# A change to a kernel

A Trainium2 kernel in raw Bass. Each change is traced through the code before it is run; then its result is given, and at the end why.

## The inputs

The reference program's inputs, by name, type and shape:

~~~text
L0_attn_x: float32 [8, 512, 256]
L0_attn_Wqkv: float32 [256, 768]
L0_attn_Wo: float32 [256, 256]
L0_attn_bo: float32 [256]
L0_ffn_ln1_w: float32 [256]
L0_ffn_ln1_b: float32 [256]
L0_ffn_w_qkv: float32 [256, 768]
L0_ffn_w_proj: float32 [256, 256]
L0_ffn_ln2_w: float32 [256]
L0_ffn_ln2_b: float32 [256]
L0_ffn_gate_w: float32 [256, 8]
L0_ffn_gate_b: float32 [8]
L0_ffn_w1: float32 [8, 256, 1024]
L0_ffn_w2: float32 [8, 1024, 256]
~~~

## The kernel

This version passes the check below. Parts that the changes do not touch are left out, as marked.

~~~python
from contextlib import ExitStack
import numpy as np
import concourse.bass as bass
from concourse import mybir
FP32 = mybir.dt.float32
BF16 = mybir.dt.bfloat16
I32 = mybir.dt.int32
U32 = mybir.dt.uint32
ALU = mybir.AluOpType
ACT = mybir.ActivationFunctionType
AX = mybir.AxisListType
BATCH, T, D, H = 8, 512, 256, 16
HD = D // H
P = 128
TT = T // P
KD = D // P
HALF = HD // 2
E = 8
HEADS_AT_ONCE = 4
GROUPS = H // HEADS_AT_ONCE
QUADS = GROUPS * TT
CHUNKS = QUADS * HEADS_AT_ONCE
VW = 32
VS = HD + 1
Q_SLOTS = (0, 1, 2, 0, 1, 0)
K_SLOTS = (0, 0, 0, 1, 1, 2)
STACK = HD * len(Q_SLOTS)
ROW_STEP = 2 * len(Q_SLOTS)
NEG = 3
STACK_DMAS = 2 * len(Q_SLOTS)
F = 4 * D
KF = F // P
TILES = BATCH * T // P + E - 1
LOG_P = P.bit_length() - 1
EPS = 1e-5
SCALE = 1.0 / HD ** 0.5
ROOM = BATCH * T
ROW = 2 * D + 1
ROUTE_STEPS = 10
SPLIT_STEPS = 7
MAX_LEAD = 6
ROWS_AHEAD = 6
EARLY = ROWS_AHEAD
LATE = TILES - EARLY
PROBS = 4
LAST_A = BATCH - 1
LAST = 2 * BATCH - 1
STAGES = 2 * BATCH + 2
PROJECTED = (
    dict(qA=(0, 3), qB=(1, 2), kA=(2, 3), kB=(3, 3), sq=(3, 3), aq=(4, 3), nq=(6, 0), sk=(6, 1),
         uq=(7, 1), ak=(7, 2), hq=(7, 2), lq=(8, 0), nk=(8, 2), uk=(9, 2), hk=(9, 3), lk=(10, 1),
         V0=(12, 0), V1=(14, 0)),
    dict(T0=(-2, 2), T1=(-1, 2), qA=(0, 0), qB=(1, 3), mq=(3, 0), kA=(3, 3), kB=(5, 3),
         mk=(7, 0), V0=(8, 3), V1=(10, 3), NG0=(14, 1)))
ATTENDED = (
    dict(TO0=(7, 3), TO1=(11, 3), TO2=(15, 3)),
    dict(NG1=(2, 2), NG2=(6, 0), TO0=(7, 3), NG3=(10, 1), TO1=(11, 0), TO2=(15, 3)))
FINISHED = (
    dict(TO3=(2, 3), TP0=(4, 0), TP1=(6, 3), WO0=(9, 3), WO1=(10, 2), R1=(11, 1), N10=(12, 0),
         N11=(12, 2), R2=(13, 1), N20=(14, 0), N21=(14, 2)),
    dict(TO3=(2, 0), TP0=(3, 2), WO0=(4, 3), TP1=(5, 1), M0=(5, 2), WO1=(7, 0), R2=(7, 1),
         N20=(8, 0), M1=(8, 0), HT0=(9, 3), N21=(10, 0), GT0=(11, 3), HT1=(13, 0), GT1=(13, 3),
         RT=(15, 0)))
PE_LAG = ({}, {})
ACT_LAG = (dict(other=1),
           dict(T1=0, qA=3, qB=3, kA=6, mq=6, kB=5, mk=3, V0=5, V1=6, NG1=0, TP0=2, R2=3,
            HT1=0, other=1))
DVE_LAG = (dict(other=0),
           dict(qA=3, qB=6, kA=6, kB=6, TO0=4, TO1=1, TO2=6, N20=2, N21=3, GT0=3, GT1=2,
            RT=1, M0=5, M1=1, other=0))
POOL_LAG = (dict(other=0), dict(mq=1, other=0))
SP_LAG = (dict(other=0), dict(mk=3, other=0))
COPY_AFTER = (1, 2)
PROJ_BANK = ("T0", "T1", "qA", "qB", "kA", "kB", "nq", "nk", "V0", "V1")
OUT_BANK = ("TO", "TP", "WO", "HT", "GT", "RT", "NG")
PARTS_OF = (("qA", "qB"), ("kA", "kB"))
def second(b):
    return b >= BATCH
def batches(n):
    there = lambda b: b if 0 <= b < 2 * BATCH else None
    return there(n), there(n - 1), there(n - 2)
def tasks(n, q, j, lag):
    now, found = CHUNKS * n + HEADS_AT_ONCE * q + j, []
    for stage in (n - 1, n, n + 1):
        projected, attended, finished = batches(stage)
        for b, places in ((finished, FINISHED), (attended, ATTENDED), (projected, PROJECTED)):
            if b is not None and (b, places) != (LAST, FINISHED):
                late = lag[second(b)]
                found += [(name, b) for name, (quad, chunk) in places[second(b)].items()
                          if CHUNKS * stage + HEADS_AT_ONCE * quad + chunk
                          + late.get(name, late.get("other", 0)) == now]
    return found
class Ring:
    def __init__(self, name, banks, sem):
        self.banks, self.uses = banks, {}
        self.used = [0] * len(banks)
        self.filled = sem(f"{name}_filled")
        self.drained = [sem(f"{name}_drained{i}") for i in range(len(banks))]
    def add(self, b, use, i):
        self.uses[b, use] = (len(self.uses) + 1, i, self.used[i])
        self.used[i] += 1
    def bank(self, b, use):
        return self.banks[self.uses[b, use][1]]
    def drain_sem(self, b, use):
        return self.drained[self.uses[b, use][1]]
    def free(self, b, use):
        _, i, before = self.uses[b, use]
        return self.drained[i], before
    def full(self, b, use):
        return self.filled, self.uses[b, use][0]
    def empty(self, b, use):
        _, i, before = self.uses[b, use]
        return self.drained[i], before + 1
def wait(eng, sem, value):
    if value > 0:
        eng.wait_ge(sem, value)
def program(nc, x, x_t, w_qkv1, w_o1, b_o, ln_t, w_qkv2, w_o2, gate_w, gate_b,
            w1, w2, cos_t, sin_t, head_sum, ident, route_consts, ones_pairs, out):
    ctx = ExitStack()
    with ctx:
        def sb(name, shape, dt=FP32):
            return ctx.enter_context(nc.sbuf_tensor(name, shape, dt))
        sems = {}
        def sem(name):
            if name not in sems:
                sems[name] = ctx.enter_context(nc.semaphore(name))
            return sems[name]
        def dram(name, shape, dt=FP32):
            return nc.dram_tensor(name, shape, dt).ap()
        x1_dram = dram("x1_dram", [BATCH, T, D])
        h1_dram = dram("h1_dram", [BATCH, T, D])
        rows_dram = dram("rows_dram", [E * ROOM + P, ROW])
        out_rows = out.rearrange("b t d -> (b t) d")
        psum = [ctx.enter_context(nc.psum_tensor(f"bank{i}", [P, T], FP32)) for i in range(8)]
        ident_sb = sb("ident_sb", [P, P])
        ident_bf = sb("ident_bf", [P, P], BF16)
        head_sum_sb = sb("head_sum_sb", [P, P])
        cos_sb = sb("cos_sb", [P, T])
        sin_sb = sb("sin_sb", [P, T])
        wqkv_sb = sb("wqkv_sb", [P, 2, KD, 3 * D])
        wo_sb = sb("wo_sb", [P, 2, KD, D])
        rows_sb = sb("rows_sb", [P, D])
        o_space = sb("o_space", [P, 2, D])
        ln_sb = sb("ln_sb", [P, 2, 2, KD])
        gate_w_sb = sb("gate_w_sb", [P, KD, E])
        gate_b_sb = sb("gate_b_sb", [P, E])
        eps_sb = sb("eps_sb", [P, 2])
        logits = sb("logits", [P, TT, E])
        def carve(space, pieces):
            at, got = 0, []
            for dims, shape, dt in pieces:
                n = int(np.prod(list(shape.values()))) * (1 if dt == FP32 else 2) // (
                    1 if dt == FP32 else 4)
                piece = space[:, at:at + n]
                if dt != FP32:
                    piece = piece.bitcast(dt)
                got.append(piece.rearrange(f"p ({dims}) -> p {dims}", **shape))
                at += n
            assert at <= space.shape[1], (at, space.shape)
            return got
        w1_space = sb("w1_space", [P, E * KD * F])
        w2_space = sb("w2_space", [P, E * KF * D])
        work_space = sb("work_space", [P, 8710])
        q_stack, k_stack = carve(w1_space, [("s h t", dict(s=2, h=H, t=T), BF16)] * 2)
        probs, oT, v_aug, onT = carve(w2_space, [
            ("s j t", dict(s=PROBS, j=HEADS_AT_ONCE, t=T), FP32),
            ("a t", dict(a=1, t=T), FP32),
            ("s n", dict(s=2, n=TT * H * VS + VW - VS), FP32),
            ("u t k c", dict(u=2, t=2, k=KD, c=P), FP32)])
        turned_late = [space[:, :].rearrange("p (t k c) -> p t k c", t=2, k=KD)
                       for space in (cos_sb, sin_sb)]
        oT = oT[:, 0, :]
        trig, rest = carve(w2_space[:, (E - 2) * KF * D:], [
            ("n t", dict(n=4, t=T), FP32), ("a c t", dict(a=2, c=2, t=T), FP32)])
        x_space, xT, sq, rs, parts = carve(work_space, [
            ("a n", dict(a=1, n=TT * D), FP32), ("k t", dict(k=KD, t=T), FP32),
            ("c t", dict(c=2, t=T), FP32), ("a t", dict(a=1, t=T), FP32),
            ("a n c t", dict(a=2, n=3, c=2, t=T), BF16)])
        (res_sb,) = carve(work_space[:, 8710 - TT * D:], [("t d", dict(t=TT, d=D), FP32)])
        rs = rs[:, 0, :]
        x_sb = x_space[:, 0, :].rearrange("p (t d) -> p t d", t=TT)
        xT_of_x = x_space[:, 0, :].rearrange("p (k t) -> p k t", k=KD)
        (w1_sb,) = carve(w1_space, [("e k f", dict(e=E, k=KD, f=F), FP32)])
        (w2_sb,) = carve(w2_space, [("e k d", dict(e=E, k=KF, d=D), FP32)])
        w1_odd, z_sb = carve(wqkv_sb[:, :, :, :].rearrange("p a k n -> p (a k n)"), [
            ("k f", dict(k=KD, f=F), FP32), ("s d", dict(s=2, d=D), FP32)])
        w1_even, rows_in, xsT, hidT, by_tile = carve(work_space, [
            ("k f", dict(k=KD, f=F), FP32), ("s d", dict(s=ROWS_AHEAD, d=ROW), FP32),
            ("s k t", dict(s=2, k=KD, t=P), FP32), ("s k t", dict(s=2, k=KF, t=P), FP32),
            ("n t e", dict(n=3, t=LATE, e=E), FP32)])
        w1_tile = (w1_odd, w1_even)
        o_sb = o_space
        past, began, row_at = (by_tile[0:1, n, :, :] for n in range(3))
        route_c = sb("route_c", [P, P + E + (E + 1) + TILES + TT + 1])
        at = np.cumsum([P, E, E + 1, TILES, TT, 1])
        rank_c, room_c, tile_c, tok_c, pad_c = (
            route_c[:, lo:hi] for lo, hi in zip(at[:-1].tolist(), at[1:].tolist()))
        ones_sb = sb("ones_sb", [P, max(TILES, E)])
        ones_bf = sb("ones_bf", [P, P], BF16)
        earlier_bf = sb("earlier_bf", [P, P], BF16)
        top = sb("top", [P, TT])
        first_best = sb("first_best", [P, TT, E])
        one_hot = sb("one_hot", [P, TT + 1, E], BF16)
        slot3 = sb("slot3", [P, TT, E])
        next_row = sb("next_row", [P, E + 1])
        token = sb("token", [P, TT])
        slot_f = sb("slot_f", [P, TT])
        slot_u = sb("slot_u", [P, TT], U32)
        counts = sb("counts", [1, E])
        counts_i = sb("counts_i", [1, E], I32)
        n_tiles = sb("n_tiles", [1, E])
        tile_end = sb("tile_end", [1, E])
        tile_start = sb("tile_start", [1, E])
        tile_e_f = sb("tile_e_f", [1, TILES])
        tile_at = sb("tile_at", [1, TILES])
        tile_expert = sb("tile_expert", [1, TILES], I32)
        tile_row = sb("tile_row", [1, TILES], I32)
        by_early = sb("by_early", [1, 3, EARLY, E])
# ... lines 219 to 250 left out
        on = sb("on", [P, TT, D])
# ... lines 252 to 261 left out
        w_in = sem("w_in")
        trig_in = sem("trig_in")
        consts_in = sem("consts_in")
        ident_ready = sem("ident_ready")
# ... lines 266 to 296 left out
        N_FIRST, N_LATER, N_CONST_OPS = 5, 10, 3
        st_banks, mx_banks, pv_bank = psum[0:4], (psum[3], psum[7]), psum[6]
        p_ring = Ring("proj", [psum[i] for i in (4, 0, 1, 2, 3, 5, 6, 7)], sem)
        o_ring = Ring("out", [psum[5], psum[7]], sem)
        mx_ring = Ring("max", mx_banks, sem)
        for n in range(-1, STAGES):
            for q in range(QUADS):
                for j in range(HEADS_AT_ONCE):
                    for name, b in tasks(n, q, j, PE_LAG):
                        if name in PROJ_BANK:
                            p_ring.add(b, name, 0 if b else len(p_ring.uses))
                        elif name[:2] in OUT_BANK:
                            o_ring.add(b, name, len(o_ring.uses) % 2 if n <= LAST_A else 0)
# ... lines 310 to 313 left out
            for g in range(GROUPS):
                for c in range(HEADS_AT_ONCE * TT):
                    mx_ring.add(b, (g, c), c % 2)
        def st_bank(b, c):
            if b < LAST_A:
                return st_banks[c % 4], CHUNKS * b + c - 3
            return st_banks[(CHUNKS * (b - LAST_A) + c) % 3], CHUNKS * b + c - 2
        def x_transposed(b):
            return xT if second(b) or b % 2 else xT_of_x
        def turned_of(b, u):
            return turned_late[u] if second(b) else onT[:, u, :, :, :]
        def trig_of(b, qk):
            return probs[:, 0, :, :] if b == 0 and qk else trig
        def tiles(ap, b):
            return ap[b].rearrange("(t p) d -> p t d", p=P)
        def pair_of(ap, b, u):
            return ap[b, 2 * u * P:2 * (u + 1) * P, :].rearrange("(t p) d -> p t d", p=P)
        def max_tiles(n, q):
            projected, attended, _ = batches(n)
            b, at = (projected, q - QUADS + MAX_LEAD)
            if at < 0:
                b, at = attended, at + QUADS
            if b is None or not second(b):
                return []
            return [(b, at // TT, HEADS_AT_ONCE * (at % TT) + j) for j in range(HEADS_AT_ONCE)]
        def split_group(n, q):
            projected, attended, _ = batches(n)
            b, at = (projected, q - QUADS + MAX_LEAD)
            if at <= 0:
                b, at = attended, at + QUADS
            if b is None or not second(b) or at % TT:
                return []
            return [(b, at // TT - 1)]
        def group_copied(n, q):
            projected, attended, finished = batches(n)
            if q == 1:
                return [] if finished is None else [(finished, GROUPS - 1)]
            return [] if attended is None or q % TT != 1 else [(attended, q // TT - 1)]
        def pv_quad(n, q):
            projected, attended, finished = batches(n)
            if q < 2:
                return [] if finished is None else [(finished, QUADS - 2 + q)]
            return [] if attended is None else [(attended, q - 2)]
        def r_count(b, which):
            return 2 * b + which if not second(b) else 2 * BATCH + (b - BATCH) + 1
        def stack_copies(eng, b, qk):
            stack, slots = ((q_stack, Q_SLOTS), (k_stack, K_SLOTS))[qk]
            wait(eng, scores, CHUNKS * (b - 1))
            for part in range(3):
                if part == 0 and second(b):
                    eng.wait_ge(high_done, 4 * (b - BATCH) + (2 * qk + 2))
                elif part == 0:
                    eng.wait_ge(p_step, 2 * SPLIT_STEPS * b + (SPLIT_STEPS * qk + 4))
                elif part == 1:
                    eng.wait_ge(mid_done, 2 * b + (qk + 1))
                else:
                    eng.wait_ge(parts_ready, 2 * b + (qk + 1))
                for slot in range(len(slots)):
                    for half in range(2 if slots[slot] == part else 0):
                        eng.dma_start(stack[2 * slot + half:STACK:ROW_STEP, b % 2, :, :],
                                      parts[:, qk, part, half, :]).then_inc(stack_in[qk], 16)
        def load_weights(eng, which, experts, free):
            for f in free:
                eng.wait_ge(*f)
            for e in experts:
                dst, src = ((w1_sb, w1), (w2_sb, w2))[which]
                eng.dma_start(dst[:, e, :, :], src[e].rearrange("(k p) f -> p k f", p=P)
                              ).then_inc(weights_in[which], 16)
        block = ctx.enter_context(nc.Block())
        @block.tensor
        def _(pe):
            pe.wait_ge(w_in, 16 * KD)
            def score(b, c):
                q, j = c // HEADS_AT_ONCE, c % HEADS_AT_ONCE
                g, kt = q // TT, q % TT
                rows = STACK + (NEG if second(b) else 0)
                if c == 0:
                    for arrived in stack_in:
                        pe.wait_ge(arrived, 16 * STACK_DMAS * (b + 1))
                if second(b) and j == 0 and kt == 0:
                    pe.wait_ge(neg_in, 16 * GROUPS * (b - BATCH) + 16 * (g + 1))
                bank, read = st_bank(b, c)
                wait(pe, exps, read)
                nc.tensor.matmul(bank[:, :],
                                 k_stack[0:rows, b % 2, HEADS_AT_ONCE * g + j,
                                         kt * P:(kt + 1) * P],
                                 q_stack[0:rows, b % 2, HEADS_AT_ONCE * g + j, :],
                                 start=True, stop=True).then_inc(scores, 1)
            def pv(b, q):
                if q == 0:
                    pe.wait_ge(*p_ring.empty(b, "V0"))
                    pe.wait_ge(*p_ring.empty(b, "V1"))
                g, kt = q // TT, q % TT
                pe.wait_ge(exps, CHUNKS * b + HEADS_AT_ONCE * (q + 1))
                if kt == 0:
                    wait(pe, oT_ready, GROUPS * b + g)
                for j in range(HEADS_AT_ONCE):
                    at = (kt * H + HEADS_AT_ONCE * g + j) * VS
                    last = nc.tensor.matmul(pv_bank[VW * j:VW * (j + 1), :],
                                            v_aug[:, 1 - b % 2, at:at + VW], probs[:, q % PROBS, j, :],
                                            start=(kt == 0), stop=(kt == TT - 1))
                last.then_inc(pv_done, 1)
            def max_score(b, g, c):
                h, qt = HEADS_AT_ONCE * g + c // TT, c % TT
                if g == 0 and c == 0:
                    for arrived in stack_in:
                        pe.wait_ge(arrived, 16 * STACK_DMAS * (b + 1))
                    if b == BATCH:
                        pe.wait_ge(exps, CHUNKS * LAST_A)
                        pe.wait_ge(o_ring.drained[1], o_used_by_a)
                wait(pe, *mx_ring.free(b, (g, c)))
                nc.tensor.matmul(mx_ring.bank(b, (g, c))[:, :],
                                 q_stack[0:STACK, b % 2, h, qt * P:(qt + 1) * P],
                                 k_stack[0:STACK, b % 2, h, :], start=True, stop=True
                                 ).then_inc(mx_ring.filled, 1)
            def task(name, b):
                kind, u = name[:2], int(name[-1]) if name[-1].isdigit() else 0
                if name in PROJ_BANK:
                    ring = p_ring
                elif kind in OUT_BANK:
                    ring = o_ring
                else:
                    return
                bank = ring.bank(b, name)
                wait(pe, *ring.free(b, name))
                if name in ("T0", "T1"):
                    pe.wait_ge(x_in[b % 2], 16 * (b // 2) + 16)
                    for t in range(TT):
                        last = nc.tensor.transpose(bank[:, t * P:(t + 1) * P],
                                                   x_sb[:, t, u * P:(u + 1) * P], ident_sb[:, :])
                elif name in ("qA", "qB", "kA", "kB"):
                    if name == "qA" and second(b):
                        pe.wait_ge(*ring.empty(b, "T0"))
                        pe.wait_ge(*ring.empty(b, "T1"))
                    elif name == "qA":
                        pe.wait_ge(x_in[b % 2], 16 * (b // 2) + 16)
                    c = ("qA", "qB", "kA", "kB").index(name)
                    for k in range(KD):
                        last = nc.tensor.matmul(bank[:, :],
                                                wqkv_sb[:, second(b), k, c * P:(c + 1) * P],
                                                x_transposed(b)[:, k, :],
                                                start=(k == 0), stop=(k == KD - 1))
                elif name in ("nq", "nk"):
                    if b == 0 and name == "nq":
                        pe.wait_ge(consts_in, 16 * N_FIRST)
                    pe.wait_ge(sq_added, 2 * b + (1 if name == "nq" else 2))
                    last = nc.tensor.matmul(bank[:, :], head_sum_sb[:, :], sq[:, 0, :],
                                            start=True, stop=True)
                elif name in ("V0", "V1"):
                    for j in range(2):
                        tt = 2 * u + j
                        for k in range(KD):
                            last = nc.tensor.matmul(bank[:, j * D:(j + 1) * D],
                                                    x_transposed(b)[:, k, tt * P:(tt + 1) * P],
                                                    wqkv_sb[:, second(b), k, 2 * D:3 * D],
                                                    start=(k == 0), stop=(k == KD - 1))
                elif kind == "TO":
                    pe.wait_ge(oT_ready, GROUPS * b + u + 1)
                    for t in range(TT):
                        last = nc.tensor.transpose(bank[:, t * P:(t + 1) * P],
                                                   oT[:, t * P:(t + 1) * P], ident_sb[:, :])
                elif kind == "NG":
                    pe.wait_ge(neg_ready, GROUPS * (b - BATCH) + (u + 1))
                    rows = bank[0:NEG * HEADS_AT_ONCE, 0:T // 2].bitcast(BF16)
                    for qt in range(TT):
                        last = nc.tensor.transpose(
                            rows[:, qt * P:(qt + 1) * P],
                            neg_parts[:, qt, :, :].rearrange("p a h -> p (a h)"), ident_bf[:, :])
                elif kind == "TP":
                    pe.wait_ge(*ring.empty(b, f"TO{GROUPS - 1}"))
                    for t in range(2):
                        for k in range(KD):
                            at = (2 * t + k) * P
                            last = nc.tensor.transpose(bank[:, at:at + P],
                                                       on[:, 2 * u + t, k * P:(k + 1) * P],
                                                       ident_sb[:, :])
                elif kind == "WO":
                    pe.wait_ge(*ring.empty(b, f"TP{u}"))
                    for t in range(2):
                        for k in range(KD):
                            last = nc.tensor.matmul(bank[:, t * D:(t + 1) * D], turned_of(b, u)[:, t, k, :],
                                                    wo_sb[:, second(b), k, :],
                                                    start=(k == 0), stop=(k == KD - 1))
                elif kind == "HT":
                    pe.wait_ge(hn_ready, TT * b + 2 * u + 2)
                    for t in range(2):
                        for k in range(KD):
                            at = (2 * t + k) * P
                            last = nc.tensor.transpose(bank[:, at:at + P],
                                                       hn[:, 2 * u + t, k * P:(k + 1) * P],
                                                       ident_sb[:, :])
                elif kind == "GT":
                    pe.wait_ge(*ring.empty(b, f"HT{u}"))
                    for t in range(2):
                        for k in range(KD):
                            last = nc.tensor.matmul(bank[:, t * E:(t + 1) * E], turned_of(b, u)[:, t, k, :],
                                                    gate_w_sb[:, k, :],
                                                    start=(k == 0), stop=(k == KD - 1))
                elif name == "RT":
                    pe.wait_ge(one_hot_ready, b - BATCH + 1)
                    for back in range(TT + 1):
                        last = nc.tensor.matmul(
                            bank[:, back * E:(TT + 1) * E],
                            ones_bf[:, :] if back else earlier_bf[:, :],
                            one_hot[:, 0:TT + 1 - back, :].rearrange("p t e -> p (t e)"),
                            start=(back == 0), stop=(back == TT))
                last.then_inc(ring.filled, 1)
            for n in range(-1, STAGES):
                projected, attended, finished = batches(n)
                if n == 1:
                    pe.wait_ge(later_in, 16 * N_LATER)
                    pe.wait_ge(consts_set, N_CONST_OPS)
                    pe.wait_ge(ident_ready, 1)
                    pe.wait_ge(pool_set, 1)
                for q in range(QUADS):
                    largest = max_tiles(n, q)
                    for j in range(HEADS_AT_ONCE):
                        if attended is not None:
                            score(attended, HEADS_AT_ONCE * q + j)
                        for tile in largest[j:j + 1]:
                            max_score(*tile)
                        if j == 1:
                            for b, quad in pv_quad(n, q):
                                pv(b, quad)
                        for name, b in tasks(n, q, j, PE_LAG):
                            task(name, b)
            for c in range(2):
                pe.wait_ge(*mx_ring.empty(LAST, (GROUPS - 1, HEADS_AT_ONCE * TT - 1 - c)))
            pe.wait_ge(early_ready, 1)
            def transpose_in(j):
                pe.wait_ge(rows_arrived[j % ROWS_AHEAD], 16 * (j // ROWS_AHEAD) + 16)
                wait(pe, xsT_ready, KD * j)
                for k in range(KD):
                    last = nc.tensor.transpose(psum[4][:, k * P:(k + 1) * P],
                                               rows_in[:, j % ROWS_AHEAD, k * P:(k + 1) * P],
                                               ident_sb[:, :])
                last.then_inc(xs_T, 1)
            def up(j, halves=(0, 1)):
                pe.wait_ge(xsT_ready, KD * j + KD)
                pe.wait_ge(w1_ready, j + 1)
                for n in halves:
                    wait(pe, gelu_done, 2 * j + (n - 3))
                    for f in range(KF // 2):
                        at = (n * KF // 2 + f) * P
                        for k in range(KD):
                            last = nc.tensor.matmul(
                                psum[2 * (j % 2) + n][:, f * P:(f + 1) * P],
                                w1_tile[j % 2][:, k, at:at + P], xsT[:, j % 2, k, :],
                                start=(k == 0), stop=(k == KD - 1))
                    last.then_inc(up_done, 1)
            def expert_of(j):
                return pe.value_load(tile_expert[0:1, j:j + 1], min_val=0, max_val=E - 1)
            def down(j, e):
                pe.wait_ge(gelu_done, 2 * j + 2)
                wait(pe, sum_done, j - 1)
                for k in range(KF):
                    last = nc.tensor.matmul(
                        psum[5 + j % 2][:, 0:D], hidT[:, j % 2, k, :],
                        w2_sb[:, bass.ds(e, 1), k, :].rearrange("p a d -> p (a d)"),
                        start=(k == 0), stop=(k == KF - 1))
                last.then_inc(down_done, 1)
            transpose_in(0)
            task("TO3", LAST)
            up(0, (0,))
            task("TP0", LAST)
            task("TP1", LAST)
            transpose_in(1)
            up(0, (1,))
            task("WO0", LAST)
            task("WO1", LAST)
            up(1)
            task("HT0", LAST)
            task("HT1", LAST)
            transpose_in(2)
            task("GT0", LAST)
            task("GT1", LAST)
            up(2, (0,))
            task("RT", LAST)
            up(2, (1,))
            pe.wait_ge(weights_in[1], 16 * E)
            down(0, expert_of(0))
            transpose_in(3)
            down(1, expert_of(1))
            for j in range(3, TILES):
                if j - 1 == EARLY:
                    pe.wait_ge(tiles_ready, 1)
                e = expert_of(j - 1)
                up(j)
                if j + 1 < TILES:
                    transpose_in(j + 1)
                down(j - 1, e)
            down(TILES - 1, expert_of(TILES - 1))
        @block.scalar
        def _(act):
            def exp(b, c):
                q, j = c // HEADS_AT_ONCE, c % HEADS_AT_ONCE
                act.wait_ge(scores, CHUNKS * b + (c + 1))
                if j == 0:
                    wait(act, pv_done, QUADS * b + q + 1 - PROBS)
                nc.scalar.activation(probs[:, q % PROBS, j, :], st_bank(b, c)[0][:, :],
                                     ACT.Exp, scale=SCALE).then_inc(exps, 1)
            def group_out(b, g):
                act.wait_ge(pv_done, QUADS * b + TT * (g + 1))
                if g:
                    act.wait_ge(*o_ring.full(b, f"TO{g - 1}"))
                elif b:
                    act.wait_ge(*o_ring.full(b - 1, f"TO{GROUPS - 1}"))
                nc.scalar.activation(oT[:, :], pv_bank[:, :], ACT.Copy).then_inc(oT_ready, 1)
            def task(name, b):
                kind, u = name[:2], int(name[-1]) if name[-1].isdigit() and name not in ("R1", "R2") else 0
                p, o = p_ring, o_ring
                if name in ("T0", "T1") and second(b):
                    act.wait_ge(*p.full(b, name))
                    nc.scalar.activation(xT[:, u, :], p.bank(b, name)[:, :], ACT.Identity,
                                         scale=ln_sb[:, 0, 0, u:u + 1], bias=ln_sb[:, 0, 1, u:u + 1]
                                         ).then_inc(p.drain_sem(b, name), 1)
                elif name in ("qA", "qB", "kA", "kB") and second(b):
                    qk, half = "qk".index(name[0]), "AB".index(name[1])
                    act.wait_ge(*p.full(b, name))
                    wait(act, stack_in[qk], 16 * STACK_DMAS * b)
                    nc.scalar.activation(parts[:, qk, 0, half, :], p.bank(b, name)[:, :], ACT.Copy
                                         ).then_inc(high_done, 1)
                elif name in ("sq", "sk"):
                    qk = "qk".index(name[1])
                    act.wait_ge(rot_done, 2 * b + (qk + 1))
                    if qk:
                        act.wait_ge(*p.full(b, "nq"))
                    elif b:
                        act.wait_ge(*p.full(b - 1, "nk"))
                    nc.scalar.activation(sq[:, :, :], rest[:, qk, :, :], ACT.Square
                                         ).then_inc(sq_done, 1)
                elif name in ("nq", "nk"):
                    qk = "qk".index(name[1])
                    act.wait_ge(*p.full(b, name))
                    wait(act, p_step, 2 * SPLIT_STEPS * b + SPLIT_STEPS * (qk - 1) + 2)
                    nc.scalar.activation(rs[:, :], p.bank(b, name)[:, :], ACT.Ln,
                                         bias=eps_sb[:, 1:2]).then_inc(p.drain_sem(b, name), 1)
                    act.wait_ge(*p.empty(b, name))
                    nc.scalar.activation(rs[:, :], rs[:, :], ACT.Exp, scale=-0.5
                                         ).then_inc(rs_ready, 1)
                elif name == "lk" and b == 0:
                    stack_copies(act, b, 1)
                elif name in ("mq", "mk"):
                    qk = "qk".index(name[1])
                    for half in PARTS_OF[qk]:
                        act.wait_ge(*p.empty(b, half))
                    nc.scalar.activation(parts[:, qk, 1, :, :], rest[:, qk, :, :], ACT.Copy
                                         ).then_inc(mid_done, 1)
                elif name in ("V0", "V1") and second(b):
                    act.wait_ge(*p.full(b, name))
                    act.wait_ge(pv_done, QUADS * (b - 1))
                    nc.scalar.activation(
                        v_aug[:, 1 - b % 2, 0:TT * H * VS].rearrange(
                            "p (t h e) -> p t h e", t=TT, h=H)[:, 2 * u:2 * u + 2, :, 0:HD],
                        p.bank(b, name)[:, :].rearrange("p (t h e) -> p t h e", t=2, h=H), ACT.Copy
                        ).then_inc(p.drain_sem(b, name), 1)
                elif kind == "NG":
                    act.wait_ge(*o.full(b, name))
                    wait(act, neg_in, 16 * GROUPS * (b - BATCH) + 16 * u)
                    nc.scalar.activation(neg_T[:, :],
                                         o.bank(b, name)[0:NEG * HEADS_AT_ONCE, 0:T // 2]
                                         .bitcast(BF16), ACT.Copy
                                         ).then_inc(o.drain_sem(b, name), 1)
                    act.wait_ge(*o.empty(b, name))
                    act.dma_start(q_stack[STACK:STACK + NEG, b % 2,
                                          HEADS_AT_ONCE * u:HEADS_AT_ONCE * (u + 1), :],
                                  neg_T[:, :]).then_inc(neg_in, 16)
                elif kind in ("TP", "HT"):
# ... lines 682 to 686 left out
                    if kind == "TP":
                        if b == BATCH:
                            act.wait_ge(*p.empty(LAST_A, "kB"))
                        nc.scalar.activation(turned_of(b, u).rearrange("p t k c -> p (t k c)"),
                                             o.bank(b, name)[:, :], ACT.Copy
# ... lines 692 to 717 left out
            def load_x(b):
                if b > BATCH:
                    act.wait_ge(*p_ring.full(b - 1, "T1"))
                elif b > 1:
                    act.wait_ge(*p_ring.full(b - 2, "V1"))
                if second(b):
                    for stored in h_out:
                        act.wait_ge(stored, 16 * (b - BATCH + 1))
                    act.dma_start(x_sb[:, :, :], tiles(h1_dram, b % BATCH)).then_inc(x_in[b % 2], 16)
                else:
                    act.dma_start(x_transposed(b)[:, :, :], x_t[b].rearrange("(k p) t -> p k t", p=P)
                                  ).then_inc(x_in[b % 2], 16)
            def load_residual(b):
                if b:
                    act.wait_ge(*o_ring.empty(b - 1, "WO1"))
                if second(b):
                    for stored in x_out:
                        act.wait_ge(stored, 16 * (b - BATCH + 1))
                    wait(act, sum_ready, 2 * (b - BATCH))
                act.dma_start(res_sb[:, :, :], tiles(x1_dram if second(b) else x, b % BATCH)
                              ).then_inc(res_in, 16)
            load_x(0)
            act.dma_start(cos_sb[:, :], cos_t).then_inc(trig_in, 16)
            act.dma_start(sin_sb[:, :], sin_t).then_inc(trig_in, 16)
            nc.scalar.preload_act_table_set("natural_log_exp_and_others")
            act.wait_ge(consts_set, N_CONST_OPS)
# ... lines 744 to 759 left out
            def gelu(j, halves=(0, 1)):
                for n in halves:
                    act.wait_ge(up_done, 2 * j + (n + 1))
                    if n == 0:
                        wait(act, down_done, j - 1)
                    half = hidT[:, j % 2, n * KF // 2:(n + 1) * KF // 2, :]
                    nc.scalar.activation(half.rearrange("p k t -> p (k t)"),
                                         psum[2 * (j % 2) + n][:, :],
                                         ACT.Gelu_apprx_tanh).then_inc(gelu_done, 1)
            def last_norm(j):
                r = rstd[:, 0, j % 2:j % 2 + 1]
                act.wait_ge(last_mv, j + 1)
                nc.scalar.activation(r, mv[:, 0, j % 2, 1:2], ACT.Ln, bias=eps_sb[:, 0:1]
                                     ).then_inc(last_ln, 1)
                act.wait_ge(last_ln, j + 1)
                nc.scalar.activation(r, r, ACT.Exp, scale=-0.5).then_inc(last_rstd, 1)
# ... lines 776 to 792 left out
        def _(dve):
# ... lines 794 to 798 left out
            ve.memset(ones_bf[:, :], 1.0).then_inc(consts_set, 1)
            dve.wait_ge(trig_in, 32)
            stepped = [0]
            def stepping(op):
                op.then_inc(dve_step, 1)
                stepped[0] += 1
            def all_steps():
                dve.wait_ge(dve_step, stepped[0])
            def max_tile(b, g, c):
                dve.wait_ge(*mx_ring.full(b, (g, c)))
                ve.tensor_reduce(negm[:, c % TT, c // TT:c // TT + 1],
                                 mx_ring.bank(b, (g, c))[:, :],
                                 axis=AX.X, op=ALU.max, negate=True
                                 ).then_inc(mx_ring.drain_sem(b, (g, c)), 1)
            def neg_split(b, g):
                last_tile = HEADS_AT_ONCE * TT - 1
                dve.wait_ge(*mx_ring.empty(b, (g, last_tile - 1)))
                dve.wait_ge(*mx_ring.empty(b, (g, last_tile)))
                if g:
                    dve.wait_ge(*o_ring.full(b, f"NG{g - 1}"))
# ... lines 819 to 854 left out
            def routing_step(b, k, op):
                op.then_inc(route_step, 1)
                dve.wait_ge(route_step, ROUTE_STEPS * b + k)
            def over(ap, n):
                return ap.unsqueeze(1).to_broadcast([P, n, E])
            def one_hots(b):
                over_e = lambda ap: ap.unsqueeze(2).to_broadcast([P, TT, E])
                routing_step(b, 1, ve.tensor_reduce(top[:, :], logits[:, :, :], axis=AX.X,
                                                    op=ALU.max))
                routing_step(b, 2, ve.tensor_tensor(first_best[:, :, :], logits[:, :, :],
                                                    over_e(top[:, :]), ALU.is_equal))
                routing_step(b, 3, ve.tensor_tensor(first_best[:, :, :], first_best[:, :, :],
                                                    over(rank_c, TT), ALU.mult))
                routing_step(b, 4, ve.tensor_reduce(top[:, :], first_best[:, :, :], axis=AX.X,
                                                    op=ALU.max))
                ve.tensor_tensor(one_hot[:, 0:TT, :], first_best[:, :, :], over_e(top[:, :]),
                                 ALU.is_equal).then_inc(one_hot_ready, 1)
            def rows_of_tokens(b, own):
                ring = o_ring
                sums = ring.bank(b, "RT")
                dve.wait_ge(*ring.full(b, "RT"))
                wait(dve, rows_free, own)
                ve.tensor_copy(row_sb[:, :, 2 * D].bitcast(U32), token[:, :]
# ... lines 878 to 881 left out
                ve.tensor_tensor(next_row[:, 0:E], next_row[:, 0:E], sums[:, TT * E:(TT + 1) * E],
                                 ALU.add).then_inc(ring.drain_sem(b, "RT"), 1)
                ve.tensor_scalar(token[:, :], token[:, :], float(T), None, ALU.add
                                 ).then_inc(route_step, 1)
# ... lines 886 to 889 left out
                routing_step(own, 10, ve.tensor_copy(slot_u[:, :], slot_f[:, :]))
                dve.wait_ge(*ring.empty(b, "RT"))
                ve.memset(wait_cell[:, :], 0.0).then_inc(slots_ready, 1)
            def moments(which, u):
                for t in range(2):
                    stepping(ve.bn_stats(stats[:, t, :], xo[:, 2 * u + t, :]))
                all_steps()
                ve.memset(wait_cell[:, :], 0.0)
                for t in range(2):
                    ve.bn_aggr(mv[:, which, 2 * u + t, :], stats[:, t, :]).then_inc(mv_ready, 1)
            def normalise(dst, which, t):
                return ve.tensor_scalar(dst, xo[:, t, :], mv[:, which, t, 0:1],
                                        rstd[:, which, t:t + 1], ALU.subtract, ALU.mult)
            def task(name, b):
                kind, u = name[:2], int(name[-1]) if name[-1].isdigit() else 0
                p, o = p_ring, o_ring
                if name in ("aq", "ak"):
                    dve.wait_ge(sq_done, 2 * b + ("qk".index(name[1]) + 1))
                    ve.tensor_tensor(sq[:, 0, :], sq[:, 0, :], sq[:, 1, :], ALU.add
                                     ).then_inc(sq_added, 1)
                elif name in ("qA", "qB", "kA", "kB"):
                    qk, half = "qk".index(name[0]), "AB".index(name[1])
                    bank = p.bank(b, name)
                    if not second(b):
# ... lines 914 to 916 left out
                        turned = trig_of(b, qk)
                        first, then = (sin_sb, cos_sb) if half else (cos_sb, sin_sb)
                        ve.tensor_tensor(turned[:, 2 * half, :], bank[:, :], first[:, :], ALU.mult)
                        ve.tensor_tensor(turned[:, 2 * half + 1, :], bank[:, :], then[:, :],
# ... lines 921 to 937 left out
                elif kind == "TO":
# ... lines 939 to 941 left out
                    if u or b:
                        dve.wait_ge(*(o.empty(b, f"TO{u - 1}") if u else
                                      o.empty(b - 1, f"TO{GROUPS - 1}")))
                    stepping(ve.reciprocal(own, heads[:, :, :, HD]))
                    if u == 0 and b:
# ... lines 947 to 953 left out
                elif kind == "WO":
# ... lines 955 to 966 left out
                    if not second(b):
                        dve.wait_ge(*o.empty(b, name))
                        moments(0, u)
                elif kind in ("M0", "M1"):
                    dve.wait_ge(*o.empty(b, f"WO{u}"))
                    moments(1, u)
                elif kind == "N1":
# ... lines 974 to 988 left out
                elif kind == "GT":
# ... lines 990 to 994 left out
                    if u:
                        dve.wait_ge(*o.empty(b, "GT0"))
                        dve.wait_ge(*o.empty(b, "GT1"))
                        one_hots(b - BATCH)
                elif name == "RT":
                    rows_of_tokens(b, b - BATCH)
            one = slice(0, 1)
            def table_step(k, op):
                op.then_inc(table_done, 1)
                dve.wait_ge(table_done, k)
            def of_expert(ap, n):
                return ap.unsqueeze(1).to_broadcast([1, n, E])
            def of_tile(n):
                return tile_c[one, 0:n].unsqueeze(2).to_broadcast([1, n, E])
# ... lines 1009 to 1041 left out
            def late_experts():
                step = lambda k, op: table_step(18 + k, op)
                dve.wait_ge(*o_ring.empty(LAST, "RT"))
                dve.wait_ge(sum_ready, 2 * BATCH)
                step(1, ve.tensor_tensor(counts[:, :], next_row[one, 0:E], room_c[one, 0:E],
# ... lines 1047 to 1109 left out
            def tile_in(j):
                dve.wait_ge(xs_T, j + 1)
                for k in range(KD):
                    ve.tensor_scalar(xsT[:, j % 2, k, :], psum[4][:, k * P:(k + 1) * P],
                                     ln_sb[:, 1, 0, k:k + 1], ln_sb[:, 1, 1, k:k + 1],
                                     ALU.mult, ALU.add).then_inc(xsT_ready, 1)
            def weights_of(j):
                e = dve.value_load(tile_expert[0:1, j:j + 1], min_val=0, max_val=E - 1)
                wait(dve, up_done, 2 * j - 2)
                ve.tensor_copy(w1_tile[j % 2][:, :, :].rearrange("p k f -> p (k f)"),
                               w1_sb[:, bass.ds(e, 1), :, :].rearrange("p a k f -> p (a k f)")
                               ).then_inc(w1_ready, 1)
            def tile_sum(j):
                dve.wait_ge(down_done, j + 1)
                ve.tensor_tensor(z_sb[:, j % 2, :], psum[5 + j % 2][:, 0:D],
                                 rows_in[:, j % ROWS_AHEAD, D:2 * D], ALU.add
                                 ).then_inc(sum_done, 1)
                dve.wait_ge(sum_done, j + 1)
                ve.bn_stats(stats[:, 0, :], z_sb[:, j % 2, :]).then_inc(last_stats, 1)
                dve.wait_ge(last_stats, j + 1)
                ve.memset(wait_cell[:, :], 0.0)
                ve.bn_aggr(mv[:, 0, j % 2, :], stats[:, 0, :]).then_inc(last_mv, 1)
            def tile_out(j):
                dve.wait_ge(last_rstd, j + 1)
                wait(dve, out_stored[j % 2], 16 * (j // 2))
                ve.tensor_scalar(o_sb[:, j % 2, :], z_sb[:, j % 2, :], mv[:, 0, j % 2, 0:1],
                                 rstd[:, 0, j % 2:j % 2 + 1], ALU.subtract, ALU.mult
                                 ).then_inc(out_ready, 1)
# ... lines 1138 to 1171 left out
        def _(pool):
# ... lines 1173 to 1177 left out
            def task(name, b):
                kind, u = name[:2], int(name[-1]) if name[-1].isdigit() else 0
                if name in ("qB", "kB") and not second(b):
                    qk = "qk".index(name[0])
                    for half in PARTS_OF[qk]:
                        pool.wait_ge(*p_ring.empty(b, half))
                    wait(pool, parts_ready, 2 * b + (qk - 1))
                    turned = trig_of(b, qk)
# ... lines 1186 to 1200 left out
                elif kind == "WO" and second(b):
                    pool.wait_ge(*o_ring.empty(b, name))
                    pool.tensor_tensor(row_sb[:, 2 * u:2 * u + 2, D:2 * D],
                                       res_sb[:, 2 * u:2 * u + 2, :], xo[:, 2 * u:2 * u + 2, :],
# ... lines 1205 to 1241 left out
        def _(sp):
# ... lines 1243 to 1245 left out
            first = (
                (head_sum_sb[:, :], head_sum), (ident_sb[:, :], ident),
                (wqkv_sb[:, 0, 0, 2 * D:3 * D], w_qkv1[0:P, 2 * D:3 * D]),
                (wqkv_sb[:, 0, 1, 2 * D:3 * D], w_qkv1[P:D, 2 * D:3 * D]),
# ... lines 1250 to 1292 left out
            def load_tile(j):
                row = sp.value_load(tile_row[0:1, j:j + 1], min_val=0, max_val=E * ROOM)
                if j >= ROWS_AHEAD:
                    sp.wait_ge(out_stored[j % 2], 16 * ((j - ROWS_AHEAD) // 2) + 16)
                sp.dma_start(rows_in[:, j % ROWS_AHEAD, :], rows_dram[bass.ds(row, P), :]
                             ).then_inc(rows_arrived[j % ROWS_AHEAD], 16)
# ... lines 1299 to 1312 left out
def lay_out(**inputs):
    a = {k.removeprefix("L0_"): np.asarray(v) for k, v in inputs.items()}
    def columns(w):
        qk = w[:, :2 * D].reshape(D, 2, H, 2, HALF).transpose(0, 1, 3, 4, 2).reshape(D, 2 * D)
        return np.ascontiguousarray(np.concatenate([qk, w[:, 2 * D:]], axis=1))
# ... lines 1318 to 1321 left out
    return {
# ... lines 1323 to 1330 left out
        "route_consts": np.concatenate([
            np.triu(np.ones((P, P)), 1), np.tile(E - np.arange(E), (P, 1)),
            np.tile(ROOM * np.arange(E + 1), (P, 1)), np.tile(np.arange(TILES), (P, 1)),
# ... lines 1334 to 1337 left out
def kernel(**inputs):
# ... lines 1339 to 1342 left out
    for name, a in lay_out(**inputs).items():
        a = np.ascontiguousarray(a)
        arrays[f"in_{name}_dram"] = a
        args[name] = nc.dram_tensor(f"in_{name}_dram", a.shape, mybir.dt.from_np(a.dtype),
                                    kind="ExternalInput").ap()
    args["out"] = nc.dram_tensor("out_0_dram", (BATCH, T, D), FP32, kind="ExternalOutput").ap()
# ... lines 1349 to 1351 left out
~~~

## The check

Each version is built for the chip and then run in the instruction-level simulator with its race detector on. The run must end, and the outputs must be finite and agree with the reference within bounds. A version can fail by a data race, a semaphore race, a deadlock, NaN or inf, wrong values, a read of memory that it has not written, or a refusal by the build. The simulator fills memory that was never written with NaN and refuses most reads of bytes that still belong to an earlier tile. The race detector takes semaphore waits and drains, with what follows from them, as order. Queue order serves between TensorE's matmuls and transposes, except in the row-tile case below; on another engine it does not order a compute instruction's write after an earlier compute instruction's read, whatever the distance. It also counts as data races, when nothing orders them, two engines on one PSUM bank and 32-partition quadrant, reads included; two matmuls from different row tiles of one tiling mode into one bank and quadrant; and two Pool instructions in which different Q7 cores both read or both write the same 16 partitions, the cores being counted from each operand's start partition. A wait on an engine's compute instruction covers its earlier compute instructions. Most reads of SBUF or PSUM bytes last written under another tensor's name are refused, padding included.

## Change 1, to the kernel above

~~~diff
--- before.py
+++ after.py
@@ -70,6 +70,7 @@
             RT=1, M0=5, M1=1, other=0))
 POOL_LAG = (dict(other=0), dict(mq=1, other=0))
 SP_LAG = (dict(other=0), dict(mk=3, other=0))
+WARM = (3, 12)
 COPY_AFTER = (1, 2)
 PROJ_BANK = ("T0", "T1", "qA", "qB", "kA", "kB", "nq", "nk", "V0", "V1")
 OUT_BANK = ("TO", "TP", "WO", "HT", "GT", "RT", "NG")
@@ -456,6 +457,9 @@
                 elif name in ("nq", "nk"):
                     if b == 0 and name == "nq":
                         pe.wait_ge(consts_in, 16 * N_FIRST)
+                        pe.wait_ge(*ring.empty(0, "qA"))
+                        pe.wait_ge(trig_in, 32)
+                        keep_clock(WARM[0])
                     pe.wait_ge(sq_added, 2 * b + (1 if name == "nq" else 2))
                     last = nc.tensor.matmul(bank[:, :], head_sum_sb[:, :], sq[:, 0, :],
                                             start=True, stop=True)
@@ -518,8 +522,14 @@
                             one_hot[:, 0:TT + 1 - back, :].rearrange("p t e -> p (t e)"),
                             start=(back == 0), stop=(back == TT))
                 last.then_inc(ring.filled, 1)
+            def keep_clock(n):
+                for _ in range(n):
+                    nc.tensor.matmul(p_ring.bank(0, "qA")[:, :], head_sum_sb[:, :], cos_sb[:, :],
+                                     start=True, stop=True)
             for n in range(-1, STAGES):
                 projected, attended, finished = batches(n)
+                if n == 0:
+                    keep_clock(WARM[1])
                 if n == 1:
                     pe.wait_ge(later_in, 16 * N_LATER)
                     pe.wait_ge(consts_set, N_CONST_OPS)
~~~

### Trace

1. The hunks, in order.
 - Hunk 1: `WARM = (3, 12)`, two repeat counts.
 - Hunk 2: in `task("nq", 0)` on PE, two new waits, on `ring.empty(0, "qA")` and `trig_in` >= 32, then `keep_clock(3)`.
 - Hunk 3: defines `keep_clock`, whose matmuls read `head_sum_sb` and `cos_sb` and write the bank of `qA` of batch 0. It is also called with 12 at n == 0.

2. Bank and shapes. For b = 0 the ring index is `len(p_ring.uses)`. `PROJECTED[0]` places `qA=(0, 3)` first, so `qA` takes index 0, which is `psum[4]`. `qB`, `kA`, `kB`, `nq` take indices 1 to 4, which are psum[0] to psum[3]. The stationary operand is [128,128] fp32 and the moving one is [128,512] fp32. The output of 512 fp32 is one 2 KiB bank, so the instruction is legal.

3. Names. `keep_clock` is defined after `task` inside the PE function, but it is called only once the stage loops run, so the closure resolves. `trig_in` and `p_ring` exist before the block.

4. The call in `nq`, b = 0. Could it overwrite `qA` before DVE has read it? `ring.empty(0, "qA")` gives (drained[0], 0 + 1), a wait for 1. DVE multiplies `bank` by cos and by sin. The line carrying the drain increment is left out (task, partly left out), but the ring's own reuse rests on the same increment. The next user of psum[4] is `qA` of batch 1, issued later on PE, with `start=True`. Queue order serves between these PE writes, and the old value is dead.

5. Operands of that call. `head_sum_sb` is one of the `first` loads, and `consts_in` >= 16 * 5 = 80 precedes the call. `cos_sb` and `sin_sb` each add 16 to `trig_in`, and 32 is the full sum, so both have landed. This call is covered on both reads.

6. Can those waits deadlock? `nq` sits at (6, 0). `qA` was issued at (0, 3), and its DVE drain needs `trig_in` 32 and `p.full` 1. ACT issues the trig loads right after `load_x(0)`, which has no waits for b = 0. Nothing there depends on `nq`, so PE proceeds. `ring.filled` is not incremented by the extra matmuls, so counts stay aligned.

7. The call at n == 0. At n = -1 `batches(-1)` is all None. `tasks` looks at stages -2, -1 and 0. Batch 0 has its earliest place at quad 0 of stage 0, so PE issues nothing at n = -1. Before the 12 matmuls the PE stream therefore contains only `pe.wait_ge(w_in, 16 * KD)`, that is 32. Even the `x_in` wait comes later, inside `qA`.

8. Does `w_in` >= 32 cover `cos_sb`? Its writer is `act.dma_start(cos_sb[:, :], cos_t).then_inc(trig_in, 16)`, a different semaphore. PE first waits on `trig_in` in hunk 2, at quad 6, after all 12 reads. The Trainium skill (DMA: Bandwidth & Descriptors) states that nothing orders DMAs across the 16 engines and that only a DMA's full completion increment shows its data has landed. The completion of the `w_in` loads does not cover it. No line closes this: the read of `cos_sb` is unordered against the DMA write.

9. Does it cover `head_sum_sb`? It is the first entry of `first`. The issuing and increment lines are left out, but PE's guard in `nq` is `consts_in` at 16 * `N_FIRST`, and that also comes after the 12 matmuls. By the printed waits this read is likewise unguarded. The `cos_sb` case alone suffices.

10. Consequence for data. The 12 products land in psum[4]. `qA` then issues with `start=(k == 0)`, which clears the bits and overwrites all 512 columns. DVE reads only after `p.full(0, "qA")`, value 1, which comes from `qA` itself. Garbage or NaN in the operands therefore does not reach an output, and wrong values are not the symptom. If the DMA has not landed at that moment, the operand is also never-written memory, which depends on timing.

11. PSUM conflict for the 12 matmuls? No other engine touches psum[4] before `qA` fills, and PE writes follow one another with full 128-row tiles. This place is sound.

12. Weighing. The unordered pair, PE reading `cos_sb` while ACT's DMA writes it, exists on every schedule. Reading still-unwritten bytes depends on DMA timing and ranks second. The forecast is a data race on `cos_sb` (with `head_sum_sb` beside it) at the warm-up placed at n == 0.

Verdict before the run: it fails with a data race (chance of passing: 4 in 100).

### Result

The version failed with a data race.

~~~text
RaceCondition: Single-core race (core 0)
READ(cos_sb) without proper synchronization with prior op WRITE(cos_sb) that updates trig_in to 16, but this READ only waited on trig_in >= 0. The prior op is SDMA packets on HWDGE queue of Activation (qActDynamicHW) engines 0,1,2,3,4,5,6,7,8,9,10,11,12,13,14,15 (#1 on engine 0).
Prior Instruction I-9870 : ACT DMACopy out=[dt.float32@cos_sb_set:[[512, 128], [1, 512]]] in=[dt.float32@in_cos_t_dram_set:[[512, 128], [1, 512]]] queue=qActDynamicHW mode=Copy oob_is_err=True cce_op=AluOpType.bypass single_packet=False ant_dge_precooked=True  update:S[trig_in]+=16
Current Instruction I-53 :  PE Matmult wait:S[w_in]>=32 out=[dt.float32@bank4_set:[[512, 128], [1, 512]]] in=[dt.float32@cos_sb_set:[[512, 128], [1, 512]], dt.float32@head_sum_sb_set:[[128, 128], [1, 128]]] start_tensor_calc=True stop_tensor_calc=True tile_size=(128, 128) tile_position=(0, 0) 
~~~

## Trying a fix

Steps 7 and 8 found this fault: I-53 is a PE warm-up matmul into bank4 guarded only by `w_in` >= 32, while I-9870, the ACT load of `cos_sb`, updates `trig_in`. Step 9's `head_sum_sb` read has the same gap. Reading `wqkv_sb` columns `qA` to `kB` need under `w_in` mends both.

~~~diff
--- before.py
+++ after.py
@@ -525,6 +525,6 @@
             def keep_clock(n):
                 for _ in range(n):
-                    nc.tensor.matmul(p_ring.bank(0, "qA")[:, :], head_sum_sb[:, :], cos_sb[:, :],
-                                     start=True, stop=True)
+                    nc.tensor.matmul(p_ring.bank(0, "qA")[:, :], wqkv_sb[:, 0, 0, 0:P],
+                                     wqkv_sb[:, 0, 0, 0:T], start=True, stop=True)
             for n in range(-1, STAGES):
                 projected, attended, finished = batches(n)
~~~

Both operands lie in columns 0 to 511 of `wqkv_sb[:, 0, 0, :]`, which the projections `qA` to `kB` of batch 0 read with `w_in` as their only weight wait. The separate `first` loads start at `2 * D`, column 512. Shapes, counts and space stay the same. The loads behind `w_in` are left out, so their range is likely rather than seen. Later rewrites through `w1_odd` come after all projections. The `nq` waits still guard the drained bank, so little risk remains. Chance of passing: 93 in 100.

The patched version passed the check.

The run confirms that `w_in` at 32 covers the new operands, which the try took as likely from left-out loads; the patched version was not run on a chip. That `w1_odd` rewrites come later also rests on left-out lines. The patch cures the fault with all 15 matmuls in place and no wait added. The `trig_in` wait in `nq` now guards no warm-up operand. Waits on `trig_in` and `consts_in` before the 12 should also do, though this was not run; they would put `qA` behind those loads too.

## Why change 1 failed

The deciding rule is in the Trainium skill (DMA: Bandwidth & Descriptors): a DMA's data has landed only once its full completion increment has arrived; here `w_in`, another transfer's semaphore, does not stand in for it. Before the change no printed PE line read the cosines that this load brings: `turned_of` reads the bytes of `cos_sb` only for the batches for which `second(b)` holds, after ACT has refilled them in `TP` or `HT`. `head_sum_sb` was first read in `nq`, behind `consts_in`.

On a chip the stale or half-landed read would reach only bank4. No printed line reads it before `qA` overwrites all 512 columns with `start=(k == 0)`. By the code, the outputs would not suffer and only the checker objects; this was not run.

The trace in hindsight. The forecast was right, and step 8 decided it.

Steps 4 and 5 rest partly on left-out lines, namely where DVE drains `qA` and where `head_sum_sb` is counted on `consts_in`.

Step 9's second race, on `head_sum_sb`, is likely but not named by the message. The patched version has neither, since its warm-up reads neither buffer. Step 10's point that the products are discarded is borne out by the code; the patched version passes with other operands, but no run tests it with stale ones.

To carry over. When dummy matmuls are added ahead of a kernel's first real work, match each operand to the semaphore of its own load and check that the engine has already waited for that full count, itself or through a wait on an engine that had waited for it, even if the result is thrown away.
